# A change to a kernel

A Trainium2 kernel in raw Bass. Each change is traced through the code before it is run; then its result is given, and at the end why.

## The inputs

From the reference program:

~~~python
kernel_name = 'mk_gnn_resnorm_d1_gnn_r8_e7dcf2'
_drawn_inputs = setup_inputs
def setup_inputs(seed: int=0):
    np.random.seed(seed)
    _w = jnp.asarray
    def _rec_inputs():
        import jax
        import jax.numpy as jnp
        _gk = jax.random.key(seed)
        x = -0.0008691 + 1 * jax.random.normal(jax.random.fold_in(_gk, 1), (12500, 128), jnp.float32)
        src = jax.random.randint(jax.random.fold_in(_gk, 2), (400000,), 0, 12500, jnp.int32)
        dst = jax.random.randint(jax.random.fold_in(_gk, 3), (400000,), 0, 12500, jnp.int32)
        _o = jnp.argsort(dst, stable=True)
        src = src[_o]
        dst = dst[_o]
        edge_type_2 = jax.random.randint(jax.random.fold_in(_gk, 12), (400000,), 0, 2, jnp.int32)
        return (x, src, dst, edge_type_2)
    x, src, dst, edge_type_2 = _rec_inputs()
    def _L0_gnn_setup():
        import jax, jax.numpy as jnp
        import numpy as np
        IN_DIM = 128
        OUT_DIM = 128
        N_NODES = 1250
        N_EDGES = 80000
        key = jax.random.key(seed)
        ks = jax.random.split(key, 9)
        X = jax.random.normal(ks[0], (N_NODES, IN_DIM), dtype=jnp.float32)
        edge_index = jax.random.randint(ks[1], (2, N_EDGES), 0, N_NODES, dtype=jnp.int64)
        edge_types = jax.random.randint(ks[2], (N_EDGES,), 0, 2, dtype=jnp.int64)
        s = 1.0 / np.sqrt(IN_DIM)
        W_data = jax.random.uniform(ks[3], (OUT_DIM, IN_DIM), minval=-s, maxval=s, dtype=jnp.float32)
        b_data = jax.random.uniform(ks[4], (OUT_DIM,), minval=-s, maxval=s, dtype=jnp.float32)
        W_control = jax.random.uniform(ks[5], (OUT_DIM, IN_DIM), minval=-s, maxval=s, dtype=jnp.float32)
        b_control = jax.random.uniform(ks[6], (OUT_DIM,), minval=-s, maxval=s, dtype=jnp.float32)
        W_self = jax.random.uniform(ks[7], (OUT_DIM, IN_DIM), minval=-s, maxval=s, dtype=jnp.float32)
        b_self = jax.random.uniform(ks[8], (OUT_DIM,), minval=-s, maxval=s, dtype=jnp.float32)
        return {'X': X, 'edge_index': edge_index, 'edge_types': edge_types, 'W_data': W_data, 'b_data': b_data, 'W_control': W_control, 'b_control': b_control, 'W_self': W_self, 'b_self': b_self}
    _L0_gnn_all = _L0_gnn_setup()
    _L0_gnn_in = {k: v for k, v in _L0_gnn_all.items() if k in ('W_data', 'b_data', 'W_control', 'b_control', 'W_self', 'b_self')}
    del _L0_gnn_all
    return {'x': x, 'src': src, 'dst': dst, 'edge_type_2': edge_type_2, 'L0_gnn_W_data': _L0_gnn_in['W_data'], 'L0_gnn_b_data': _L0_gnn_in['b_data'], 'L0_gnn_W_control': _L0_gnn_in['W_control'], 'L0_gnn_b_control': _L0_gnn_in['b_control'], 'L0_gnn_W_self': _L0_gnn_in['W_self'], 'L0_gnn_b_self': _L0_gnn_in['b_self']}
def setup_inputs(seed=0):
    import zlib
    import numpy as np
    out = dict(_drawn_inputs(seed))
    spreads = {}
    factors = {'L0_gnn_b_self': 3.344}
    for name, (base, spread) in spreads.items():
        noise = np.random.default_rng([zlib.crc32(name.encode()), seed]).standard_normal(out[name].shape)
        drawn = base * np.exp(spread * noise) if base else spread * noise
        out[name] = jnp.asarray(drawn.astype(out[name].dtype))
    for name, factor in factors.items():
        out[name] = (out[name] * factor).astype(out[name].dtype)
    return out
~~~

## The kernel

This version passes the check below. Parts that the changes do not touch are left out, as marked.

~~~python
from collections import namedtuple
from contextlib import ExitStack
import numpy as np
import concourse.bass as bass
from concourse import mybir
F32 = mybir.dt.float32
F32R = mybir.dt.float32r
BF16 = mybir.dt.bfloat16
F16 = mybir.dt.float16
I32 = mybir.dt.int32
ALU = mybir.AluOpType
ACT = mybir.ActivationFunctionType
AX = mybir.AxisListType
P = 128
D = 128
GT = 5
WIN = 32
EPS = 1e-5
WIDE = 512
GROUP = 160
COLS = 2 * GROUP
NODES = 20
# ... lines 23 to 26 left out
TURNS = GROUP // NODES
DGROUPS = 40
DENSE = GROUP * DGROUPS
PASSES = 2 * DGROUPS
BATCHES = PASSES * TURNS
GATHER_0 = 1585
EPOCH = 8
EPOCH_NODES = 4 * 2 * GT * EPOCH
MARGIN = 64
SPAN = EPOCH_NODES + 2 * MARGIN + WIN
WIN_0 = 4 * GATHER_0 - MARGIN
KEY_TILES = 1620
EW = 64
PAIR = 2 * EW
# ... lines 41 to 47 stand in the diff
def gnn_resnorm(nc, x, src, dst, etype, w_data, b_data, w_ctrl, b_ctrl, w_self, b_self, out):
    N, _ = x.shape
    E, = src.shape
    TILES = E // P
    GROUPS = (TILES - GATHER_0) // GT
    PAIRS = GROUPS // 2
    EPOCHS = -(-PAIRS // EPOCH)
    KGROUPS = -(-DENSE // KNODES)
    XBLOCKS = -(-N // P)
    SIDE = XBLOCKS // 2 // TURNS * TURNS
    HALVES = (XBLOCKS - SIDE, SIDE)
    XCH = XBLOCKS // XB
# ... lines 60 to 65 stand in the diff
    slots = [0] + [TURNS * p + o for p in range(PASSES) for o in (3, 7)][:-1]
    gather_step = [slots[i * (len(slots) - 1) // (PAIRS - 1)] for i in range(PAIRS)]
    taken = set()
    def place(s):
        while s in taken:
            s += 1
        taken.add(s)
        return s
    sum_step = [place(s + 1) for s in gather_step]
    assert all(b == a + 1 for a, b in zip(gather_step, sum_step))
    def batch_of(g):
        nb = KBATCHES * g
        return 2 * TURNS * (nb // TURNS) + nb % TURNS
    def last_batch_of(g):
        nb = KBATCHES * g + KBATCHES - 1
        return 2 * TURNS * (nb // TURNS) + TURNS + nb % TURNS
    ptr_step, key_step = {}, {}
    for g in range(1, KGROUPS):
        ptr_step[g] = place(6 if g == 1 else max(batch_of(g) - 22, key_step[g - 1] + 4))
        key_step[g] = place(batch_of(g) - 5)
        assert key_step[g] < batch_of(g) - 2
        assert g < 2 or ptr_step[g] >= key_step[g - 1] + 4 and key_step[g] >= last_batch_of(g - 2) - 1
    def fin_step(G):
        return TURNS * (2 * G + 2) + TURNS - 1
# ... lines 90 to 94 left out
    for e in range(EPOCHS):
        base = WIN_0 + EPOCH_NODES * e
        n0 = max(base, DENSE)
        n1 = N if e == EPOCHS - 1 else base + EPOCH_NODES
        k = -(-(n1 - n0) // P)
        cut = [n0 + (n1 - n0) * i // k for i in range(k + 1)]
        end = sum_step[min(EPOCH * (e + 1), PAIRS) - 1]
# ... lines 102 to 107 left out
    assert TAIL == 4 and ends[0].dense and ends[1].dense and not any(v.dense for v in ends[2:])
    units = []
    for s, v in sorted((w for w in wanted if w not in tail_wanted), key=lambda w: w[0]):
        turn = place(max([s] + [u.turn + 1 for u in units[-1:]] + [u.out + 1 for u in units[-2:-1]]))
        first = max(turn + 1, units[-1].out + 1 if units else 0)
        gaps = [t for t in range(first, first + TURNS // 2) if t % TURNS == TURNS - 1 and t not in taken]
        units.append(v._replace(turn=turn, out=place(gaps[0] if gaps else first)))
    assert all(b.turn > a.out for a, b in zip(units, units[2:]))
    UNITS = len(units)
    last_of = {(v.n0 - WIN_0) // EPOCH_NODES: i for i, v in enumerate(units) if not v.dense}
    epoch_of = {i: e for e, i in last_of.items()}
    assert sorted(last_of) == list(range(EPOCHS - 1))
    turn_at = {v.turn: i for i, v in enumerate(units)}
    out_at = {v.out: i for i, v in enumerate(units)}
    assert len(turn_at) == UNITS and len(out_at) == UNITS
    for v in units:
        if not v.dense:
            e = (v.n0 - WIN_0) // EPOCH_NODES
            assert e + 2 >= EPOCHS or v.out + 2 < sum_step[EPOCH * (e + 2) - 1]
        else:
            assert v.out < fin_step(v.n0 // GROUP + 2), v
            assert v.out < key_step.get(v.n0 // KNODES + DEG_RING, BATCHES + TURNS)
    TURN_END = BATCHES + 3
    STEPS = max(max(taken) + 4, BATCHES + TURNS)
    assert max(v.out for v in units) < BATCHES + TURNS
    gather_at = {s: r for r, s in enumerate(gather_step)}
    sums_at = {s: r for r, s in enumerate(sum_step)}.get
    keys_at = {s: g for g, s in key_step.items()}.get
# ... lines 136 to 142 stand in the diff
        return s if 0 <= s < BATCHES else None
    def apply_at(s):
        return s - TURNS if TURNS <= s < BATCHES + TURNS else None
    def on_act(n, z):
        lasts = n // TURNS + (n % TURNS == TURNS - 1 and z == 1)
# ... lines 148 to 158 stand in the diff
        k, more = SIDE // TURNS, HALVES[0] - SIDE
        return list(range(k * r, k * r + k)) + [SIDE + i for i in range(more) if r == TURNS - more + i]
    job, jobs = {}, 2
    for s in range(STEPS):
        here = [k for k, f in (("keys", keys_at), ("ptr", ptr_at), ("sums", sums_at),
                               ("turn", turn_at.get), ("out", out_at.get))
                if f(s) is not None]
        assert len(here) <= 1, (s, here)
        if here:
            job[s] = jobs
            jobs += 1
# ... lines 170 to 172 left out
    def ptr_job(g):
        return 0 if g == 0 else job[ptr_step[g]]
    ctx = ExitStack()
    with ctx:
# ... lines 177 to 181 left out
        def sem(name):
            return ctx.enter_context(nc.semaphore(name))
# ... lines 184 to 190 left out
        x2_raw = under("x2_raw", [P, XBLOCKS, 2 * D])
        x2 = sb("x2", [P, XBLOCKS, 2 * D], F32R)
# ... lines 193 to 204 left out
        w_t = sb("w_t", [P, 3, D])
        bias3 = sb("bias3", [P, D])
# ... lines 207 to 226 left out
        std = sb("std", [P, 2])
        rstd = sb("rstd", [P, 2])
        shift = sb("shift", [P, 2])
        eps_t = sb("eps_t", [P, 1])
# ... lines 231 to 251 left out
        turned = cnt[:, 0:SIDE * COLS].rearrange("p (j c) -> p j c", j=TURNS)
        def counts(q, half):
            if half:
                return turned[:, :, 2 * NODES * q:2 * NODES * q + 2 * NODES]
            return cnt[:, COLS * q:COLS * q + COLS].rearrange("p (j c) -> p j c", j=TURNS)
# ... lines 257 to 264 left out
        iota_q, iota_p = iotas[:, 0:2 * XBLOCKS], iotas[:, 2 * XBLOCKS:2 * XBLOCKS + P]
# ... lines 266 to 283 left out
        assert O + GROUPS + 3 * D <= CELL
        K = KCOLS
# ... lines 286 to 290 left out
        b9_f = acc_1f[0:9, 7 * K:7 * K + D]
        b9_h = acc_1f[0:9, 7 * K + D:7 * K + D + D // 2].bitcast(BF16)
        assert 7 * K + D + D // 2 <= 2 * SPAN and 3 * K <= 3 * D
        acc_all = cnt_raw[:, 0:XBLOCKS * P]
# ... lines 295 to 307 left out
        apply_ps = psum("apply_ps")
        sum_ps = psum("sum_ps")
        misc = psum("misc")
        end_ps = [build_ps[1][:, 0:D], build_ps[1][:, WIDE:WIDE + D], build_ps[0][:, WIDE:WIDE + D],
                  apply_ps[:, 0:D]]
        HOT = slice(0, WIN)
        TABLES = slice(WIN, WIN + P + 2 * XBLOCKS)
        IOTA_N = slice(WIN + P + 2 * XBLOCKS, WIN + P + 2 * XBLOCKS + P // 2)
        hot_table = const_ps[:, HOT].bitcast(BF16)
        tables = const_ps[:, TABLES].bitcast(BF16).rearrange("p (w r) -> p w r", r=2)
        table_p = tables[:, 0:P, :]
        table_q = (tables[:, P:P + 2 * HALVES[0], :], tables[:, P + 2 * HALVES[0]:P + 2 * XBLOCKS, :])
        iota_n = const_ps[:, IOTA_N].bitcast(BF16)
        staged_c = start_hot[:, :, :].rearrange("p k n -> p (k n)")[:, 0:IOTA_N.stop]
        twice = staged_c[:, TABLES].bitcast(BF16).rearrange("p (w r) -> p w r", r=2)
        lists_loaded = [sem(f"lists_loaded{i}") for i in range(len(LISTS))]
# ... lines 324 to 329 stand in the diff
        win_loaded = [sem(f"win_loaded{i}") for i in range(2)]
        xu_loaded = [sem(f"xu_loaded{i}") for i in range(3)]
        iota_done = sem("iota_done")
        ident_zero = sem("ident_zero")
        ident_ready = sem("ident_ready")
        dve_step = sem("dve_step")
        act_step = sem("act_step")
        lists_ready = sem("lists_ready")
        lists_turned = sem("lists_turned")
        lists_stored = sem("lists_stored")
        weights_turned = sem("weights_turned")
        wt_ready = sem("wt_ready")
        dkeys_ready = sem("dkeys_ready")
        dkeys_written = sem("dkeys_written")
        tail_ready = sem("tail_ready")
# ... lines 345 to 352 left out
        rows_ready = sem("rows_ready")
# ... lines 354 to 399 left out
        src_k, dst_k, typ_k = (a[0:KEY_TILES * P].rearrange("(c p e) -> c p e", c=DKCH, p=P)
                               for a in (src, dst, etype))
        src_v, dst_v, typ_v = (a.rearrange("(t e) -> t e", e=P) for a in (src, dst, etype))
        key_flat = key_dram.rearrange("r w -> (r w)").rearrange("(c p e) -> c p e", c=DKCH, p=P)
        key0_flat = key0_dram.rearrange("r w -> (r w)").rearrange("(p e) -> p e", p=P)
        key1_flat = key1_dram.rearrange("r w -> (r w)").rearrange("(c p e) -> c p e", c=2, p=P)
        LATE_UNITS = -(-N // P)
        WINDOWS = -(-N // LW)
        assert WINDOWS * LW == XBLOCKS * P
# ... lines 409 to 414 left out
        KEY_STORES = key_stores(DKCH - 1)
        def late_rows(u):
            return min(P, N - u * P)
        @block.sync
        def _(sp):
            def load_lists(b):
                for k, view in enumerate((src_g, dst_g, typ_g)):
                    sp.dma_start(list_i[b][k][0:LISTS[b], :], view[b * P:b * P + LISTS[b], :]
# ... lines 423 to 430 left out
            def store_unit(i, n0, r):
                sp.wait_ge(out_ready, i + 1)
                sp.dma_start(out[n0:n0 + r, :], y_sb[0:r, i % 2, :]).then_inc(out_written[i % 2], 16)
            def load_dkeys(c):
                for k, view in enumerate((src_k, dst_k, typ_k)):
                    sp.dma_start(dk_in[c % 2][k], view[c, :, :]).then_inc(dkeys_loaded[c % 2], 16)
            def store_dkeys(c):
                sp.wait_ge(dkeys_ready, c + 1)
                if c == 0:
                    sp.dma_start(key0_flat, dk_f).then_inc(dkeys_written, 16)
# ... lines 441 to 446 stand in the diff
            for b in range(1, len(LISTS)):
                load_lists(b)
            for k, w in enumerate((w_self, w_data, w_ctrl)):
                sp.dma_start(w_nat[:, k, :], w).then_inc(weights_loaded, 16)
            sp.dma_start(base_i, dst_g[:, 0:1].rearrange("g o -> o g"), allow_slow_non_contiguous=True
# ... lines 452 to 471 stand in the diff
            for s in range(STEPS):
                g = ptr_at(s + 2)
                if g is not None and g + 1 < KGROUPS:
                    sp.wait_ge(win_taken, g + 1)
                    load_window(g + 1)
                if s - 3 in out_at:
                    i = out_at[s - 3]
                    if i + 3 < UNITS:
                        sp.wait_ge(y_ready, i + 1)
                        load_unit(i + 3, units[i + 3].n0, units[i + 3].r)
                    store_unit(i, units[i].n0, units[i].r)
                if s == TURN_END - 24:
                    sp.wait_ge(ptr_ready, KGROUPS)
                    sp.wait_ge(keys_ready, KGROUPS)
                    for j, v in enumerate(ends):
# ... lines 487 to 498 left out
            with sp.If(general > 0):
                for k, b in enumerate((b_data, b_ctrl)):
                    sp.dma_start((late_data, late_bias)[k], b.partition_broadcast(P)
                                 ).then_inc(late_bias_loaded, 16)
                with sp.Fori(0, TILES) as t:
                    sp.wait_ge(late_tile_done, t + 1)
                    for k, view in enumerate((src_v, dst_v, typ_v)):
# ... lines 506 to 519 left out
        def _(pool):
# ... lines 521 to 529 left out
            pool.iota(iota_q[:, 0:2 * HALVES[0]], pattern=[[XBLOCKS, 2], [1, HALVES[0]]], base=1,
                      channel_multiplier=0).then_inc(iota_done, 1)
            pool.iota(iota_q[:, 2 * HALVES[0]:2 * XBLOCKS], pattern=[[XBLOCKS, 2], [1, SIDE]], base=1 + HALVES[0],
                      channel_multiplier=0).then_inc(iota_done, 1)
            pool.iota(iota_p, pattern=[[1, P]], base=0, channel_multiplier=0).then_inc(iota_done, 1)
            pool.iota(iota_i, pattern=[[2, P]], base=0, channel_multiplier=0).then_inc(iota_done, 1)
            def gather_keys(g):
                pool.wait_ge(ptr_ready, g + 1)
                if g in (0, 1, 3):
                    pool.wait_ge(dkeys_written, key_stores(0 if g == 0 else 1 if g == 1 else DKCH - 1))
                pool.indirect_dma_start(
                    out=key_raw[:, :], out_offset=None, in_=keys_in(g),
                    in_offset=bass.IndirectOffsetOnAxis(ap=key_at[:, 0:1], axis=1),
                ).then_inc(keys_gathered, 16)
# ... lines 544 to 552 stand in the diff
                    slot = (2 * GT * ps + i) % SLOTS
                    col = (2 * ps + i % 2) * GT + i // 2
                    pool.indirect_dma_start(
                        out=rows[:, slot, 0:D], out_offset=None, in_=x,
                        in_offset=bass.IndirectOffsetOnAxis(ap=src_t[:, col:col + 1], axis=0),
                    ).then_inc(gathered[slot], 16)
                    if ps == 0 and i == 1:
                        gather_keys(0)
                if ps in key_round:
                    gather_keys(key_round[ps])
            pool.wait_ge(flag_ready, 1)
            general = pool.value_load(flag[0:1, 0:1], min_val=0, max_val=1)
            with pool.If(general > 0):
                pool.iota(iota_late, pattern=[[1, LW]], base=0, channel_multiplier=0).then_inc(iota_done, 1)
                with pool.Fori(0, TILES) as t:
                    pool.wait_ge(late_loaded, (t + 1) * 48)
                    pool.sem_inc(late_turn, 1)
                    pool.indirect_dma_start(
                        out=late_x, out_offset=None, in_=x,
                        in_offset=bass.IndirectOffsetOnAxis(ap=late_i[:, 0:1], axis=0),
                    ).then_inc(late_gathered, 16)
        @block.tensor
        def _(pe):
# ... lines 576 to 585 stand in the diff
                    last.then_inc(lists_turned, 1)
            def starts_to_rows(g):
                pe.wait_ge(starts_ready, g + 1)
                pe.matmul(misc[:, 0:131], start_hot[:, 1, 0:P], win_f[:, :], start=True, stop=True
# ... lines 590 to 602 stand in the diff
                    pe.wait_ge(sg_ready, ps)
                for i in range(2 * GT):
                    g, j = i % 2, i // 2
                    slot = (2 * GT * ps + i) % SLOTS
                    pe.wait_ge(gathered[slot], 16 * (ps // AHEAD + 1))
                    part, st = slice(64 * g, 64 * g + 64), g * GT + j
                    last = pe.matmul(sum_ps[part, 0:D + 1], hot[:, st, :], rows[:, slot, 0:D + 1],
                                     start=(j == 0), stop=(j == GT - 1))
                last.then_inc(rows_used, 1)
            def build(n):
                s, H = QUADS * (n % 2), HALVES[n // TURNS % 2]
                pe.wait_ge(onehot_ready, n + 1)
                for z in range(2):
                    if n and z and n % TURNS == 0:
                        pe.wait_ge(last_moved, n // TURNS)
                    elif n:
                        pe.wait_ge(evacuated, on_act(n - 1, z))
                    if n == 0:
                        pe.wait_ge(lists_stored, 2 * len(LISTS))
# ... lines 622 to 629 left out
            def apply(a):
                t, r = divmod(a, TURNS)
                G, half = divmod(t, 2)
                blocks = [half * HALVES[0] + q for q in dense_rows(r, half)]
                if r == 0:
                    pe.wait_ge(evacuated, on_act(TURNS * t + TURNS - 1, 0))
# ... lines 636 to 638 left out
                if G == 0:
                    pe.wait_ge(x2_ready, max(blocks) // XB + 1)
                sums = apply_ps[:, 0:COLS].rearrange("p (j c) -> p j c", j=TURNS)
                for b in blocks:
                    for k in range(2):
                        last = pe.matmul(sums, x2[:, b, D * k:D * k + D], counts(b - half * HALVES[0], half),
                                         start=(b == 0 and k == 0), stop=(r == TURNS - 1 and half == 1
                                                                          and b == blocks[-1] and k == 1))
                last.then_inc(applied, 1)
            def turn_sums(ps):
                pe.wait_ge(sg_ready, ps + 1)
# ... lines 650 to 671 left out
            def dense_out(v, o, xt):
                pe.wait_ge(fin_taken, (v.n0 + v.r - 1) // GROUP + 1)
                pe.matmul(o, xt, w_t[:, 0, :], start=True, stop=False)
                for t in range(2):
                    pe.matmul(o, fin[:, t, v.c0:v.c0 + v.r], w_t[:, 1 + t, :], start=False, stop=False)
                a = v.n0 % (DEG_RING * KNODES)
                return pe.matmul(o, fin_deg[:, a:a + v.r], bias9[:, :], start=False, stop=True)
            def sparse_out(v, o, xt):
                pe.matmul(o, xt, w_t[:, 0, :], start=True, stop=False)
                for t in range(2):
                    pe.matmul(o, acc[:, v.buf, t, v.c0:v.c0 + v.r], w_t[:, 1 + t, :], start=False, stop=False)
                return pe.matmul(o, acc_deg[:, v.buf, v.c0:v.c0 + v.r], bias3[:, :], start=False, stop=True)
            def unit_out(i):
                v = units[i]
                pe.wait_ge(wt_ready, 1)
# ... lines 687 to 695 stand in the diff
                if batch_at(s) is not None:
                    build(batch_at(s))
                if s in gather_at:
                    gather_sums(gather_at[s])
                if s in job:
                    pe.wait_ge(misc_free, job[s])
                if keys_at(s) is not None:
                    turn_keys(keys_at(s))
                if ptr_at(s) is not None:
                    starts_to_rows(ptr_at(s))
                if s == TURN_END:
# ... lines 707 to 709 left out
                if s in turn_at:
                    turn_x(turn_at[s])
# ... lines 712 to 714 left out
            for j, v in enumerate(ends):
# ... lines 716 to 727 left out
            with pe.If(general > 0):
                with pe.Fori(0, TILES) as t:
# ... lines 730 to 732 left out
                    pe.matmul(apply_ps[:, 0:2 * D], late_xt, w_t[:, 1:3, :].rearrange("p k d -> p (k d)"),
# ... lines 734 to 739 left out
                for u in range(LATE_UNITS):
# ... lines 741 to 746 left out
                    pe.matmul(apply_ps[0:r, 0:D], x_t[:, 1, 0:r], w_t[:, 0, :], start=True, stop=False)
                    pe.matmul(apply_ps[0:r, 0:D], acc_all[:, u * P:u * P + r], ident[:, :],
                              start=False, stop=False)
                    pe.matmul(apply_ps[0:r, 0:D], acc_deg[:, 0, 0:r], bias3[:, :], start=False, stop=True
                              ).then_inc(late_both_ready, 1)
        @block.scalar
        def _(act):
            def store_lists(b):
                k = LISTS[b]
                for f, to in enumerate((src_t, key_t)):
                    act.wait_ge(lists_turned, 2 * b + f + 1)
                    o = to[:, b * P * GT:(b * P + k) * GT].rearrange("p (g j) -> p j g", j=GT)
# ... lines 759 to 768 stand in the diff
                               ).then_inc(hi_ready, 1)
            def take_sums(ps):
                act.wait_ge(rows_used, ps + 1)
                if ps:
                    act.wait_ge(misc_full, job[sum_step[ps - 1]] + 1)
                act.activation(sg[:, :], sum_ps[:, 0:D + 1], ACT.Copy).then_inc(act_step, 1)
                act.wait_ge(act_step, ps + 1)
                act.activation(zg, t_mask[:, :], ACT.Copy, scale=sg[:, D:D + 1]).then_inc(sg_ready, 1)
            def evacuate(n):
                t, r = divmod(n, TURNS)
                H = HALVES[t % 2]
                if t:
                    act.wait_ge(applied, TURNS * (t - 1) + r + 1)
                for z in range(1 if r == TURNS - 1 else 2):
# ... lines 783 to 785 left out
                    act.activation(o, i.rearrange("p h (m b) -> p b h m", b=H), ACT.Copy
                                   ).then_inc(evacuated, 1)
            def take_keys(g):
                act.activation(key_pq[:, g % 2, :, :].rearrange("p k q -> p (k q)"), misc[:, 0:2 * P], ACT.Copy)
                o = KNODES * (g % DEG_RING)
                degrees = misc[0:9, 2 * P:4 * P].rearrange("p (h q) -> p q h", h=2)[:, 0:KNODES // 2, :]
                act.activation(fin_deg[0:9, o:o + KNODES].rearrange("p (q h) -> p q h", h=2), degrees, ACT.Copy
                               ).then_inc(misc_free, 1)
            def take_x(i):
                act.activation(x_t[:, i % 2, 0:units[i].r], misc[:, 0:units[i].r], ACT.Copy
                               ).then_inc(misc_free, 1)
            def deviate(i, r):
                act.wait_ge(mv_ready, i + 1)
                act.activation(std[0:r, i % 2:i % 2 + 1], mv[0:r, i % 2, 1:2], ACT.Sqrt, bias=eps_t[0:r, 0:1]
                               ).then_inc(std_ready, 1)
            def normalise(i, r):
                act.wait_ge(scales_ready, i + 1)
# ... lines 803 to 821 stand in the diff
                if batch_at(s) is not None:
                    evacuate(batch_at(s))
                if s in gather_at:
                    take_sums(gather_at[s])
                if keys_at(s) is not None or s in turn_at:
                    act.wait_ge(misc_full, job[s] + 1)
                if keys_at(s) is not None:
                    take_keys(keys_at(s))
                if s in turn_at:
                    take_x(turn_at[s])
                if s - 1 in out_at:
# ... lines 833 to 835 left out
                if s == TURN_END + 1:
                    act.wait_ge(end_turned, 1)
                    for j, v in enumerate(ends):
                        last = act.activation(end_xt[:, j, 0:v.r], build_ps[0][:, j * P:j * P + v.r], ACT.Copy)
                    last.then_inc(end_xt_ready, 1)
            act.wait_ge(end_mv_ready, 1)
            act.activation(end_std, end_mv[:, :, 1], ACT.Sqrt, bias=eps_t[:, 0:1]).then_inc(end_std_ready, 1)
# ... lines 843 to 849 left out
            with act.If(general > 0):
                with act.Fori(0, TILES) as t:
                    act.wait_ge(late_turned, t + 1)
                    act.activation(late_xt, misc[:, 0:P], ACT.Copy).then_inc(late_xt_ready, 1)
                act.wait_ge(late_added, TILES * WINDOWS)
                for u in range(LATE_UNITS):
                    i = UNITS + u
                    r = late_rows(u)
                    act.wait_ge(late_turned, TILES + u + 1)
                    act.activation(x_t[:, 1, 0:r], misc[:, 0:r], ACT.Copy).then_inc(late_xt_ready, 1)
                    deviate(i, r)
                    normalise(i, r)
        @block.vector
        def _(dve):
            steps = [0]
            def step(ins):
# ... lines 866 to 873 stand in the diff
            dve.memset(acc_deg[:, :, :], 1.0)
            dve.memset(deg_c[:, :, :], 1.0)
            dve.memset(bias3[:, :], 0.0).then_inc(dve_step, 1)
            dve.memset(win_f[:, 130:131], 1.0)
            dve.memset(deg_all[:, :], 1.0)
            steps[0] += 1
            step(dve.memset(x2_raw[:, XBLOCKS - 1, D:2 * D], 0.0))
            dve.sem_inc(tail_ready, 1)
            dve.memset(acc[:, 0, :, :], 0.0)
            dve.memset(acc_deg[0:2, 0, :], 0.0)
# ... lines 884 to 889 left out
            dve.tensor_single_scalar(part_i[:, 5:6], part_i[:, 4:5], 9, ALU.logical_shift_right)
            dve.tensor_single_scalar(part_i[:, 7:8], part_i[:, 3:4], 1, ALU.bitwise_and)
            step(dve.tensor_single_scalar(low[:, 0:1], part_i[:, 1:2], float(EPOCH_NODES), ALU.mult))
            dve.tensor_scalar(low[:, 1:2], low[:, 0:1], float(WIN_0 + SPAN - WIN), None, ALU.add)
            step(dve.tensor_scalar(low[:, 0:1], low[:, 0:1], float(WIN_0), None, ALU.add))
            def prepare_lists(b):
                k = LISTS[b]
                back = -float(EPOCH_NODES * (P // (2 * EPOCH)) * b)
                s_i, d_i, t_i = list_i[b]
                s_f, k_f, r_f = list_f
# ... lines 900 to 906 stand in the diff
                step(dve.tensor_scalar(r_f[0:k, :], d_i[0:k, :], back, base_p[0:k, b, 1:2], ALU.add, ALU.subtract))
                dve.scalar_tensor_tensor(out=k_f[0:k, :], in0=t_i[0:k, :], scalar=0.5,
                                         in1=r_f[0:k, :], op0=ALU.mult, op1=ALU.add).then_inc(lists_ready, 1)
            prepare_lists(0)
            dve.wait_ge(iota_done, 7)
            dve.tensor_single_scalar(staged_c[:, HOT].bitcast(BF16), hot_i, 0.5, ALU.mult)
            dve.tensor_copy(staged_c[:, IOTA_N].bitcast(BF16), iota_i)
            twice_p, twice_q = twice[:, 0:P, :], twice[:, P:P + 2 * XBLOCKS, :]
            for r in range(2):
                dve.tensor_copy(twice_p[:, :, r], iota_p)
# ... lines 917 to 919 left out
            def make_hot(ps):
                if ps:
                    dve.wait_ge(rows_used, ps)
                if ps == 0:
                    dve.wait_ge(lists_stored, 2)
                elif 2 * ps % P == 0:
                    dve.wait_ge(lists_stored, 2 * (2 * ps // P + 1))
                keys = key_t[:, 2 * GT * ps:2 * GT * ps + 2 * GT]
# ... lines 928 to 931 left out
            def prepare_dense_keys(c):
                s_i, d_i, t_i = dk_in[c % 2]
# ... lines 934 to 938 left out
                step(dve.tensor_single_scalar(dk_p, s_i, P - 1, ALU.bitwise_and))
                dve.tensor_copy(kf[:, :, 0], dk_p)
                step(dve.tensor_single_scalar(s_i, s_i, 7, ALU.logical_shift_right))
                dve.scalar_tensor_tensor(out=kf[:, :, 1], in0=t_i, scalar=float(XBLOCKS), in1=s_i,
# ... lines 943 to 949 left out
            dve.tensor_scalar(ptr[:, 1, 0:1], part_f[:, 0:1], KNODES // 2 - 0.5, -4.0 * N, ALU.is_gt, ALU.mult)
# ... lines 951 to 983 left out
            def prepare_keys(g):
                dve.wait_ge(keys_gathered, 16 * (g + 1))
                if g:
                    dve.wait_ge(misc_free, key_job(g - 1) + 1)
                raw = key_raw[:, :].rearrange("p (e k) -> p k e", k=3)
                dve.tensor_scalar(ok_even, raw[:, 2, 0:EW], -float(KNODES * g), nodes[:, 0:1], ALU.add, ALU.is_equal)
                step(dve.tensor_scalar(ok_odd, raw[:, 2, :], -float(KNODES * g), nodes[:, 1:2], ALU.add, ALU.is_equal))
                dve.tensor_copy(key_n[:, 0, 0, :], raw[:, 0, 0:EW])
                dve.tensor_tensor(key_odd[:, 0, :], raw[:, 0, :], ok_odd, ALU.mult)
                step(dve.scalar_tensor_tensor(out=key_odd[:, 1, :], in0=raw[:, 1, :], scalar=1.0, in1=ok_odd,
                                              op0=ALU.add, op1=ALU.mult))
                dve.scalar_tensor_tensor(out=key_n[:, 1, 0, :], in0=raw[:, 1, 0:EW], scalar=1.0, in1=ok_even,
                                         op0=ALU.add, op1=ALU.mult)
                dve.tensor_reduce(deg_new[:, 0:1], ok_even, AX.X, ALU.add)
                dve.tensor_reduce(deg_new[:, 1:2], ok_odd, AX.X, ALU.add)
                step(dve.tensor_tensor(key_n[:, :, 1, :], key_odd[:, :, 0:EW], key_odd[:, :, EW:PAIR], ALU.add))
                step(dve.tensor_single_scalar(key_ctrl, key_n[:, 1, :, :], XBLOCKS + 0.5, ALU.is_gt))
                step(dve.tensor_reduce(deg_1[:, :], key_ctrl, AX.X, ALU.add))
                ctrl = deg_1[:, :].unsqueeze(2).to_broadcast([P, 2, 3])
                both = deg_new[:, :].unsqueeze(2).to_broadcast([P, 2, 3])
                dve.tensor_copy(deg_c[:, :, 3:6], ctrl)
                dve.tensor_tensor(deg_c[:, :, 0:3], both, ctrl, ALU.subtract).then_inc(keys_ready, 1)
                if KNODES * (g + 1) > DENSE:
                    dve.wait_ge(keys_ready, g + 1)
                    step(dve.scalar_tensor_tensor(out=deg_new[:, :], in0=nodes, scalar=float(DENSE - KNODES * g),
                                                  in1=deg_new[:, :], op0=ALU.is_lt, op1=ALU.mult))
                dve.tensor_tensor(deg_ok[:, :], deg_ok[:, :], deg_new[:, :], ALU.add)
            def make_onehots(n):
                nb = TURNS * (n // (2 * TURNS)) + n % TURNS
                half, s = n // TURNS % 2, QUADS * (n % 2)
# ... lines 1014 to 1027 left out
            def move_last(n):
                t, r = divmod(n, TURNS)
                if t:
                    dve.wait_ge(applied, TURNS * t)
# ... lines 1032 to 1036 left out
            def take_fin(G):
                dve.wait_ge(applied, 2 * TURNS * (G + 1))
                o = fin[:, :, GROUP * (G % 2):GROUP * (G % 2) + GROUP]
                dve.tensor_copy(o.rearrange("p t (b i h) -> p t b i h", i=QUADS, h=2),
                                apply_ps[:, 0:COLS].rearrange("p (b h i t) -> p t b i h", h=2, i=QUADS, t=2)
                                ).then_inc(fin_taken, 1)
            def split_bias():
                dve.wait_ge(bias9_loaded, 48)
                step(dve.tensor_copy(b9_h, b9_f))
                dve.tensor_scalar(bias9[0:9, :], b9_h, pick9[0:9, 0:1], None, ALU.mult)
                step(dve.tensor_tensor(b9_f, b9_f, b9_h, ALU.subtract))
                for k in (1, 2):
                    step(dve.tensor_copy(b9_h, b9_f))
                    last = dve.scalar_tensor_tensor(out=bias9[0:9, :], in0=b9_h, scalar=pick9[0:9, k:k + 1],
                                                    in1=bias9[0:9, :], op0=ALU.mult, op1=ALU.add)
                    if k == 1:
                        step(dve.tensor_tensor(b9_f, b9_f, b9_h, ALU.subtract))
                last.then_inc(bias9_ready, 1)
            def split_lo(c):
                dve.wait_ge(hi_ready, c + 1)
                dve.tensor_tensor(x2[:, c * XB:c * XB + XB, D:2 * D], x2_raw[:, c * XB:c * XB + XB, D:2 * D],
                                  x2f[:, c * XB:c * XB + XB, 0:D], ALU.subtract).then_inc(x2_ready, 1)
            def add_sums(ps):
                e = ps // EPOCH
                bases = [dve.value_load(off_i[:, 2 * ps + g:2 * ps + g + 1], min_val=0, max_val=SPAN - WIN)
                         for g in range(2)]
                dve.wait_ge(misc_full, job[sum_step[ps]] + 1)
                for g, base in enumerate(bases):
                    if ps or g:
                        dve.wait_ge(acc_step, 2 * ps + g)
# ... lines 1067 to 1071 left out
                dve.wait_ge(acc_step, 2 * ps + 2)
# ... lines 1073 to 1087 left out
            def scales(i, r):
                dve.wait_ge(std_ready, i + 1)
                step(dve.reciprocal(rstd[0:r, i % 2:i % 2 + 1], std[0:r, i % 2:i % 2 + 1]))
# ... lines 1091 to 1093 left out
            def take_out(i):
                v = units[i]
                dve.wait_ge(misc_full, job[v.out] + 1)
                if i >= 2:
                    dve.wait_ge(out_written[i % 2], 16 * (i // 2))
                residual(i, v.r, misc, i % 3)
                dve.sem_inc(misc_free, 1)
                if i in epoch_of:
                    e = epoch_of[i]
                    skip = max(DENSE - WIN_0 - EPOCH_NODES * e, 0)
# ... lines 1104 to 1123 stand in the diff
                    take_fin(fin_at[s])
                if batch_at(s) is not None and s % TURNS == TURNS - 1:
                    move_last(s)
                if batch_at(s + 2) is not None:
                    make_onehots(s + 2)
                if split_at(s) is not None:
                    split_lo(split_at(s))
                if sums_at(s) is not None:
                    add_sums(sums_at(s))
                if ptr_at(s) is not None:
                    take_starts(ptr_at(s))
                if s in out_at:
                    take_out(out_at[s])
                if s in gather_at and gather_at[s] + 1 < PAIRS:
                    make_hot(gather_at[s] + 1)
                if s in epoch_at:
                    next_epoch(epoch_at[s])
                if s - 2 in out_at:
                    scales(out_at[s - 2], units[out_at[s - 2]].r)
                if ptr_at(s + 4) is not None:
                    find_starts(ptr_at(s + 4))
                if keys_at(s + 3) is not None:
# ... lines 1146 to 1152 stand in the diff
            e, rest = EPOCHS - 1, N - WIN_0 - EPOCH_NODES * (EPOCHS - 1)
            step(dve.tensor_reduce(deg_sum[:, e:e + 1], acc_deg[0:2, e % 2, 0:rest], AX.X, ALU.add))
            dve.tensor_reduce(deg_all[:, 2:3], deg_ok[:, :], AX.X, ALU.add)
            step(dve.tensor_reduce(deg_all[0:2, 0:1], deg_sum[:, :], AX.X, ALU.add))
            dve.sem_inc(total_ready, 1)
            for j in range(TAIL):
                dve.wait_ge(end_summed, j + 1)
                r = ends[j].r
                step(dve.scalar_tensor_tensor(out=end_y[0:r, j, :], in0=end_ps[j][0:r, :], scalar=0.0,
                                              in1=end_x[0:r, j, :], op0=ALU.max, op1=ALU.add))
                step(dve.bn_stats(end_stats[0:r, j, :], end_y[0:r, j, :]))
# ... lines 1164 to 1178 left out
            with dve.If(general > 0):
# ... lines 1180 to 1186 left out
                with dve.Fori(0, TILES) as t:
# ... lines 1188 to 1194 left out
                    dve.tensor_tensor(late_both[:, 0:D], apply_ps[:, 0:D], late_data, ALU.add)
                    dve.tensor_tensor(late_both[:, D:2 * D], apply_ps[:, D:2 * D], late_bias, ALU.add
# ... lines 1197 to 1217 left out
                for u in range(LATE_UNITS):
# ... lines 1219 to 1221 left out
                    residual(i, late_rows(u), apply_ps, 1)
# ... lines 1223 to 1239 left out
~~~

## The check

Each version is built for the chip and then run in the instruction-level simulator with its race detector on. The run must end, and the outputs must be finite and agree with the reference within bounds. A version can fail by a data race, a semaphore race, a deadlock, NaN or inf, wrong values, a read of memory that it has not written, or a refusal by the build. The simulator fills memory that was never written with NaN and refuses most reads of bytes that still belong to an earlier tile.

## Change 1, to the kernel above

~~~diff
--- before.py
+++ after.py
@@ -41,7 +41,7 @@
 SLOTS = 20
 AHEAD = 2
 XB = 7
-FIRST_X = 4
+FIRST_X = 2
 DKCH = 15
 DEG_RING = 4
 Unit = namedtuple("Unit", "n0 r turn out dense buf c0")
@@ -60,6 +60,7 @@
     XLAST = N - (XBLOCKS - 1) * P
     KCOLS = KEY_TILES // DKCH
     LISTS = [min(P, GROUPS - b * P) for b in range(-(-GROUPS // P))]
+    assert len(LISTS) == 3
     assert (TILES - GATHER_0) % (2 * GT) == 0 and XBLOCKS % XB == 0 and DENSE > WIN_0
     assert 2 * QUADS * HALVES[0] <= WIDE and DENSE + 4 * NODES <= 4 * KEY_TILES
     assert KEY_TILES % DKCH == 0 and SLOTS == AHEAD * 2 * GT
@@ -136,7 +137,7 @@
     ptr_at = {s: g for g, s in ptr_step.items()}.get
     fin_at = {fin_step(G): G for G in range(DGROUPS)}
     epoch_at = {sum_step[EPOCH * (e + 1) - 1] + 1: e for e in range(EPOCHS - 1)}
-    key_round = {min(r for r in range(PAIRS) if gather_step[r] >= s + (6 if g == 1 else 11)): g
+    key_round = {min(r for r in range(PAIRS) if gather_step[r] >= s + (2 if g == 1 else 9)): g
                  for g, s in ptr_step.items()}
     assert len(key_round) == KGROUPS - 1
     def batch_at(s):
@@ -148,11 +149,10 @@
         return 2 * n + z + 1 - lasts
     def split_at(s):
         return FIRST_X + s if s < XCH - FIRST_X else None
-    def dkeys_at(s):
-        if s == 1:
-            return 1
-        c = s - TURNS + 2
-        return c if 2 <= c < DKCH else None
+    dkey_step = {1: 1}
+    dkey_step.update((TURNS - 1 + c, c) for c in range(2, DKCH))
+    dkeys_at = dkey_step.get
+    assert len(dkey_step) == DKCH - 1 and max(dkey_step) < min(min(turn_at), ptr_step[2] - 4)
     def dense_rows(r, half):
         if half:
             return list(range(r, SIDE, TURNS))
@@ -324,6 +324,7 @@
         bases_loaded = sem("bases_loaded")
         dkeys_loaded = [sem(f"dkeys_loaded{i}") for i in range(2)]
         weights_loaded = sem("weights_loaded")
+        bias3_loaded = sem("bias3_loaded")
         x_loaded = [sem(f"x_loaded{i}") for i in range(XCH)]
         bias9_loaded = sem("bias9_loaded")
         bias9_ready = sem("bias9_ready")
@@ -441,6 +442,14 @@
                 if c < 2:
                     sp.dma_start(key1_flat[c, :, :], dk_f).then_inc(dkeys_written, 16)
                 sp.dma_start(key_flat[c, :, :], dk_f).then_inc(dkeys_written, 16)
+            def load_x(c):
+                full = XB if c < XCH - 1 else XB - 1
+                rows_c = x[c * XB * P:(c * XB + full) * P, :].rearrange("(b p) d -> p b d", p=P)
+                sp.dma_start(x2_raw[:, c * XB:c * XB + full, D:2 * D], rows_c).then_inc(x_loaded[c], 16)
+                if c == XCH - 1:
+                    sp.wait_ge(tail_ready, 1)
+                    sp.dma_start(x2_raw[0:XLAST, XBLOCKS - 1, D:2 * D], x[(XBLOCKS - 1) * P:N, :]
+                                 ).then_inc(x_loaded[c], 16)
             load_lists(0)
             load_dkeys(0)
             load_window(0)
@@ -452,20 +461,20 @@
                          ).then_inc(bases_loaded, 16)
             load_dkeys(1)
             store_dkeys(0)
-            sp.wait_ge(tail_ready, 1)
-            sp.dma_start(x2_raw[0:XLAST, XBLOCKS - 1, D:2 * D], x[(XBLOCKS - 1) * P:N, :]
-                         ).then_inc(x_loaded[XCH - 1], 16)
-            for k, b in enumerate((b_data, b_ctrl, b_self)):
-                sp.dma_start(bias3[k:k + 1, :], b.rearrange("(o d) -> o d", o=1)).then_inc(weights_loaded, 16)
-            load_dkeys(2)
+            load_x(0)
             sp.wait_ge(win_taken, 1)
             load_window(1)
+            load_dkeys(2)
+            for c in range(1, XCH):
+                load_x(c)
+            sp.wait_ge(tail_ready, 1)
+            for k, b in enumerate((b_data, b_ctrl, b_self)):
+                sp.dma_start(bias3[k:k + 1, :], b.rearrange("(o d) -> o d", o=1)).then_inc(bias3_loaded, 16)
+                sp.dma_start(b9_f[3 * k:3 * k + 3, :], b.partition_broadcast(3)).then_inc(bias9_loaded, 16)
             for c in range(1, DKCH):
                 store_dkeys(c)
                 if c + 2 < DKCH:
                     load_dkeys(c + 2)
-            for k, b in enumerate((b_data, b_ctrl, b_self)):
-                sp.dma_start(b9_f[3 * k:3 * k + 3, :], b.partition_broadcast(3)).then_inc(bias9_loaded, 16)
             sp.wait_ge(dkeys_written, KEY_STORES)
             for i in range(3):
                 load_unit(i, units[i].n0, units[i].r)
@@ -544,9 +553,9 @@
             pool.wait_ge(rows_ready, 1)
             for ps in range(PAIRS):
                 if ps == 0:
-                    pool.wait_ge(lists_stored, 2)
+                    pool.wait_ge(lists_stored, 1)
                 if ps * 2 % P == 0 and ps > 0:
-                    pool.wait_ge(lists_stored, 2 * (ps * 2 // P + 1))
+                    pool.wait_ge(lists_stored, 2 * (ps * 2 // P) + 1)
                 if ps >= AHEAD:
                     pool.wait_ge(rows_used, ps - AHEAD + 1)
                 for i in range(2 * GT):
@@ -576,10 +585,10 @@
             def turn_lists(b):
                 k = LISTS[b]
                 bank = (build_ps[0], build_ps[1])
-                pe.wait_ge(lists_ready, b + 1)
-                if b:
-                    pe.wait_ge(lists_stored, 2 * b)
                 for f in range(2):
+                    pe.wait_ge(lists_ready, 2 * b + f + 1)
+                    if b:
+                        pe.wait_ge(lists_stored, 2 * b - 1 + f)
                     for j in range(GT):
                         last = pe.transpose(bank[f][:, j * P:j * P + k],
                                             list_f[f][0:k, j * P:(j + 1) * P], ident[0:k, 0:k])
@@ -590,13 +599,12 @@
                           ).then_inc(misc_full, 1)
             pe.wait_ge(ident_ready, 1)
             turn_lists(0)
-            pe.wait_ge(weights_loaded, 16 * 6)
+            starts_to_rows(0)
+            pe.wait_ge(weights_loaded, 16 * 3)
             for k in range(3):
                 last = pe.transpose(apply_ps[:, k * D:(k + 1) * D], w_nat[:, k, :], ident[:, :])
             last.then_inc(weights_turned, 1)
-            starts_to_rows(0)
-            for b in range(1, len(LISTS)):
-                turn_lists(b)
+            turn_lists(1)
             def gather_sums(ps):
                 pe.wait_ge(hot_ready, ps + 1)
                 if ps:
@@ -687,9 +695,12 @@
                 out_of = dense_out if v.dense else sparse_out
                 if v.dense:
                     pe.wait_ge(bias9_ready, 1)
+                else:
+                    pe.wait_ge(bias3_loaded, 48)
                 out_of(v, misc[0:v.r, 0:D], x_t[:, i % 2, 0:v.r]).then_inc(misc_full, 1)
             pe.wait_ge(misc_free, 1)
             turn_keys(0)
+            turn_lists(2)
             for s in range(STEPS):
                 if apply_at(s) is not None:
                     apply(apply_at(s))
@@ -759,10 +770,6 @@
                     i = build_ps[f][:, 0:GT * P].rearrange("p (j g) -> p j g", j=GT)
                     act.activation(o[:, 0:4, :], i[:, 0:4, 0:k], ACT.Copy)
                     act.activation(o[:, 4, :], i[:, 4, 0:k], ACT.Copy).then_inc(lists_stored, 1)
-            def load_x(c):
-                full = XB if c < XCH - 1 else XB - 1
-                rows_c = x[c * XB * P:(c * XB + full) * P, :].rearrange("(b p) d -> p b d", p=P)
-                act.dma_start(x2_raw[:, c * XB:c * XB + full, D:2 * D], rows_c).then_inc(x_loaded[c], 16)
             def split_hi(c):
                 act.wait_ge(x_loaded[c], 16 if c < XCH - 1 else 32)
                 act.activation(x2[:, c * XB:c * XB + XB, 0:D], x2_raw[:, c * XB:c * XB + XB, D:2 * D], ACT.Copy
@@ -803,19 +810,19 @@
                 act.activation(y_sb[0:r, i % 2, :], y_sb[0:r, i % 2, :], ACT.Identity,
                                bias=shift[0:r, i % 2:i % 2 + 1], scale=rstd[0:r, i % 2:i % 2 + 1]
                                ).then_inc(out_ready, 1)
-            for c in range(XCH):
-                load_x(c)
+            act.wait_ge(rows_ready, 1)
+            act.activation(std[:, 0:1], eps_t[:, 0:1], ACT.Sqrt)
             store_lists(0)
-            for c in range(FIRST_X):
-                split_hi(c)
-                if c == 1:
-                    act.wait_ge(weights_turned, 1)
-                    act.activation(w_t[:, :, :].rearrange("p k d -> p (k d)"), apply_ps[:, 0:3 * D],
-                                   ACT.Copy).then_inc(wt_ready, 1)
-                if c == 2 or c == 3:
-                    store_lists(c - 1)
+            act.wait_ge(weights_turned, 1)
+            act.activation(w_t[:, :, :].rearrange("p k d -> p (k d)"), apply_ps[:, 0:3 * D], ACT.Copy
+                           ).then_inc(wt_ready, 1)
+            split_hi(0)
+            store_lists(1)
             act.wait_ge(misc_full, key_job(0) + 1)
             take_keys(0)
+            store_lists(2)
+            for c in range(1, FIRST_X):
+                split_hi(c)
             for s in range(STEPS):
                 if split_at(s) is not None:
                     split_hi(split_at(s))
@@ -866,8 +873,8 @@
                 ins.then_inc(dve_step, 1)
                 steps[0] += 1
                 dve.wait_ge(dve_step, steps[0])
+            dve.memset(eps_t[:, :], EPS)
             dve.memset(rows[:, :, D:D + 1], 1.0).then_inc(rows_ready, 1)
-            dve.memset(eps_t[:, :], EPS)
             dve.memset(deg_ok[:, :], 0.0)
             dve.memset(fin_deg[:, :], 0.0)
             dve.memset(bias9[:, :], 0.0)
@@ -900,7 +907,7 @@
                 dve.wait_ge(lists_loaded[b], 48)
                 if b:
                     dve.wait_ge(lists_turned, 2 * b)
-                dve.tensor_copy(s_f[0:k, :], s_i[0:k, :])
+                dve.tensor_copy(s_f[0:k, :], s_i[0:k, :]).then_inc(lists_ready, 1)
                 step(dve.tensor_single_scalar(base_p[0:k, b, 0:1], d_i[0:k, 0:1], back, ALU.add))
                 step(dve.tensor_scalar(base_p[0:k, b, 1:2], base_p[0:k, b, 0:1], low[0:k, 0:1], low[0:k, 1:2],
                                        ALU.max, ALU.min))
@@ -1104,20 +1111,18 @@
                     dve.tensor_reduce(deg_sum[:, e:e + 1], acc_deg[0:2, e % 2, skip:EPOCH_NODES], AX.X, ALU.add)
                 moments(i, v.r)
             take_starts(0)
+            prepare_lists(1)
             make_hot(0)
             dve.wait_ge(bases_loaded, 16)
             step(dve.tensor_tensor(base_f, base_i, low_i, ALU.subtract))
             step(dve.tensor_scalar(off_i, base_f, 0.0, float(SPAN - WIN), ALU.max, ALU.min))
             dve.wait_ge(ident_ready, 1)
             dve.tensor_copy(ident16[:, :], ident[:, :])
-            prepare_lists(1)
-            split_lo(0)
-            split_lo(1)
+            prepare_keys(0)
             prepare_lists(2)
-            prepare_keys(0)
             make_onehots(0)
             make_onehots(1)
-            for c in range(2, FIRST_X):
+            for c in range(FIRST_X):
                 split_lo(c)
             for s in range(STEPS):
                 if s in fin_at:
@@ -1146,7 +1151,7 @@
                     prepare_keys(keys_at(s + 3))
                 if dkeys_at(s) is not None:
                     prepare_dense_keys(dkeys_at(s))
-                if s == 2 * TURNS + 4:
+                if s == 2 * TURNS - 4:
                     split_bias()
             dve.wait_ge(misc_free, JOBS)
             dve.memset(end_mv, 1.0)
~~~

### Trace

1. The hunks in order.
 - `FIRST_X` 4→2.
 - `assert len(LISTS) == 3`.
 - `key_round` offsets 6/11→2/9.
 - `dkeys_at` from a dict, chunks 2..14 one step later.
 - New semaphore `bias3_loaded`.
 - `load_x` moves from ACT to SP (`x2_raw`, `x_loaded`).
 - SP prelude reordered; `b9_f` loaded early.
 - Pool waits lower on `lists_stored`.
 - PE `turn_lists` waits per half; `starts_to_rows(0)` before the weight transposes; `turn_lists(2)` after `turn_keys(0)`; `weights_loaded` 96→48.
 - `unit_out` waits `bias3_loaded`.
 - ACT prelude reordered with an early Sqrt into `std`.
 - DVE: `eps_t` memset first, `lists_ready` incremented twice per list, prelude reordered, `split_bias` at step 12 instead of 20.

2. Build asserts. TILES = 400000/128 = 3125 and GROUPS = (3125-1585)/5 = 308, so LISTS = [128, 128, 52], length 3. TURNS = 160/20 = 8. `dkey_step` is 1→1, then 9..21→2..14: 14 entries, which is DKCH-1. Its maximum, 21, must be below `ptr_step[2] - 4` and the first turn. KNODES is left out; 240 fits the printed arithmetic (12 batches), giving batch_of(1)=20, key_step[1]=15, batch_of(2)=48 and ptr_step[2] at least 26, so 21 < 22. Dense units follow `fin_step(0)` = 23 as far as printed; the list `wanted` is left out. The assert plausibly holds.

3. Are the list handshakes consistent? DVE now increments `lists_ready` at `s_f` and again at `k_f`, totals 2b+1 and 2b+2. PE waits `2 * b + f + 1`; half 0 reads `s_f`, half 1 reads `k_f`. Nothing rewrites `s_f` after its copy, and the next list waits `lists_turned, 2 * b`. For b=1, bank 0 needs `lists_stored` 1, which is ACT's store of half 0, and bank 1 needs 2. For b=2 the values are 3 and 4. ACT puts the increment on the later of its two copies from the bank, and its queue is strict FIFO. While PE overwrites `build_ps[0]`, ACT may still read `build_ps[1]`: separate tensors.

4. Does Pool read `src_t` too early? `for f, to in enumerate((src_t, key_t))` stores `src_t` first. Count 1 means list 0's `src_t` is done. At ps=64 the wait is 2·1+... with `ps * 2 // P` = 1, so 3: list 1's `src_t`. At ps=128 it is 5. All correct. `make_hot` still waits 2, 4 and 6 for `key_t`.

5. Prelude deadlock, engine by engine.
 - PE: lists 0, starts 0 (DVE), weights, lists 1 (`lists_ready` 3, 4), `misc_free` 1, keys 0, lists 2, loop.
 - ACT: stores lists 0, waits `weights_turned`, split 0, stores lists 1, keys 0, stores lists 2.
 - DVE: `take_starts(0)`, `prepare_lists(1)` on `lists_turned` 2, `make_hot(0)` on `lists_stored` 2, `prepare_keys(0)` on the gather, `prepare_lists(2)` on `lists_turned` 4, onehots.
 
 Each wait points to something earlier. PE's list 1 precedes keys 0, and DVE provides list 1 before `prepare_keys(0)`. `build(0)` waits `lists_stored` 6, supplied by ACT before its loop. Pool's `gather_keys(0)` needs `ptr_ready` 1 and SP's store 0, both upstream. Could starts 0 secretly need `weights_turned`? `find_starts` is left out; nothing printed says so. Chunk 0's keys cannot have needed it, since SP formerly waited for `dkeys_ready` before issuing the biases that the old count of 96 included.

6. SP chain: load window 1 after `win_taken` 1, then chunk 2 into `dk_in[0]`, whose reader finished because `store_dkeys(0)` waited `dkeys_ready` 1. `load_x(13)` waits `tail_ready`, which DVE gives early. `store_dkeys(1)` comes from DVE step 1; c=3 is loaded after store 1 and used at step 10; c=14 at step 21. Window 2 loads after all stores and is needed at `find_starts(2)`, step 22 or later. No cycle.

7. `x2` counts. Chunks 0..13; 0 and 1 are split before the loop, 2..13 at s=0..11. Chunk 13 gets two increments of 16 on `x_loaded[13]`, and `split_hi` waits the whole 32, so neither transfer can stand in for the other. The tail memset precedes `tail_ready` through `step`. `apply(0)` at step 8 needs chunk 0; step 15 reaches block 49, chunk 7; step 16 reaches block 90, chunk 12, split at s=10; block 97 needs chunk 13, split at s=11. Every split comes before its apply.

8. Biases. `bias3` is zeroed with a `dve_step` that `step` waits on before `tail_ready`, so the DMA lands after the memset. Its printed readers are `sparse_out` and the late path. `unit_out` waits `bias3_loaded` 48 for sparse units; sparse units exist for every epoch but the last, so the tail's sparse ends on the same PE queue come after. Does removing 48 from `weights_loaded` strand a wait? Three weight DMAs give exactly 48.

9. `b9_f` sits at columns 756..884 of `acc_1f`, `b9_h` up to 948 of 960. The dense-key scratch is apparently below 7·108 = 756; its definition is left out. Its load now overlaps chunk processing, but `split_bias` at step 12 waits `bias9_loaded` 48 and already ran at step 20 among the chunks, so it lies apart from them. Epoch 0's end, which can touch buffer 1, comes after eight pairs, around step 28. `bias9` is complete well before a dense unit, which waits `bias9_ready`.

10. Earlier key gathers. gather steps start 0, 3, 7, 11; g=1 moves from round 4 to round 3. Pool then waits `ptr_ready` 2 (DVE step 6) and key store 1; round 3 needs `rows_used` 2, from step 3. `prepare_keys(1)` runs at step 12. Is `key_raw` overwritten under a reader? `ptr_ready` g+1 comes from a DVE step after `prepare_keys(g-1)`, so no.

11. The early Sqrt reads `eps_t` after `rows_ready`; the `eps_t` memset is now ahead of the incrementing memset in DVE's strict FIFO. Output `std[:, 0:1]` is fp32 in SBUF, later overwritten by ACT's own `deviate`; DVE reads it only after `std_ready`. The default bias is the builder's affair and not printed.

12. Moved DVE work: `prepare_keys(0)` now precedes `prepare_lists(2)`, and the base arithmetic follows `prepare_lists(1)`. Whether `key_n`, `base_f` and the list buffers share bytes is left out; `key_raw` was already gathered concurrently with list work.

13. Weighing: no printed line yields a cycle, a short count or an early read. The riskiest new access is PE overwriting `build_ps[0]` after only one half is stored, closed by `pe.wait_ge(lists_stored, 2 * b - 1 + f)`. What remains is unseen aliasing among the staging buffers, most of whose uses move later than before. The forecast is a pass.

Verdict before the run: it passes the check (chance of passing: 77 in 100).

### Result

The version passed the check. It also gave the right result on a Trainium2 chip.

## Why change 1 passed

A near version deadlocked:

~~~text
DeadlockException: Deadlock detected!
simulate(): machine quiescent with 7 timeline(s) still parked — deadlock:
  Core 0: DVE waits for SP, SP waits for DVE.
  The program has branches, so an instruction said to be still to come may never run.
  Core 0: DVE is stuck at I-41016 (TensorScalarPtr, kernel.py:972): win_loaded0 (Sem124) is 32 and must be >= 64. SP I-176 (DMACopy, kernel.py:427) would add 16, but comes 4 instructions after I-170, where SP is stuck; 25 more instructions would add to it.
[cut]
~~~

From that version to this one:

~~~diff
--- before.py
+++ after.py
@@ -151,7 +151,7 @@
         return FIRST_X + s if s < XCH - FIRST_X else None
     dkey_step = {1: 1}
-    dkey_step.update((TURNS + c, c) for c in range(2, DKCH))
+    dkey_step.update((TURNS - 1 + c, c) for c in range(2, DKCH))
     dkeys_at = dkey_step.get
-    assert len(dkey_step) == DKCH - 1 and max(dkey_step) < min(turn_at)
+    assert len(dkey_step) == DKCH - 1 and max(dkey_step) < min(min(turn_at), ptr_step[2] - 4)
     def dense_rows(r, half):
         if half:
~~~

The tightest place is the last dense-key chunk. On DVE, `prepare_dense_keys` comes after `find_starts(ptr_at(s + 4))` within a step. SP runs `store_dkeys(c)` for every chunk, then waits `dkeys_written`, and only in its own step loop calls `load_window(g + 1)` for window 2. So chunk 14 must be prepared before the step in which DVE looks for window 2.

`(TURNS - 1 + c, c)` puts chunk 14 at step 21; with `ptr_step[2]` = 26 (the left-out KNODES taken as 240), `find_starts(2)` runs at 22. The new assert, `max(dkey_step) < min(min(turn_at), ptr_step[2] - 4)`, makes the build hold that gap.

The near version used `TURNS + c`, so chunk 14 sat at step 22, behind that `find_starts`. Its message fits: DVE waits for `win_loaded0` at 64 with 32 there, which is window 0 loaded and window 2 missing. SP stands at I-170, ahead of the load I-176; its wait is not printed, likely `dkeys_ready` for chunk 14. The old assert looked only at `turn_at`.

The rule comes from the code's queue order and the message: a wait cannot depend on work queued behind it on the same engine.

The trace in hindsight. Step 6 decided it, setting "c=14 at step 21" against "step 22 or later" for window 2; step 2 supplied the assert. Both rest on KNODES = 240, which is left out.

Step 9 is false in "already ran at step 20 among the chunks, so it lies apart from them": the old `dkeys_at` gave chunk 14 at step 20, prepared just before `split_bias` in that step, and the old `b9_f` loads followed every store. The overlap is new, and the layout lines are left out. The clean simulator run settles that doubt there, and the chip gave the right result.

Step 12 also rested on left-out buffers. Step 13 named the `build_ps[0]` overwrite as riskiest; its closing line is sound, but the near run shows the narrower margin was chunk 14.

To carry over. When staged work is shifted by a step, compare its last trip with the first wait whose producer queues behind that work on another engine, and include the order inside one step; here one step decides between a pass and a deadlock.
